# A change to a kernel

A Trainium2 kernel in raw Bass. Each change is traced through the code before it is run; then its result is given, and at the end why.

## The inputs

From the reference program:

~~~python
kernel_name = 'mk_macaron_d1_jaxref_r8_84b541'
_drawn_inputs = setup_inputs
def setup_inputs(seed: int=0):
    np.random.seed(seed)
    _w = jnp.asarray
    def _L0_attn_setup():
        import jax, jax.numpy as jnp
        import numpy as np
        B, T, C = (64, 32, 128)
        N_HEAD, HEAD_SIZE, KV_RANK = (16, 64, 128)
        BLOCK_SIZE = 32
        key = jax.random.key(seed)
        ks = jax.random.split(key, 5)
        HD = N_HEAD * HEAD_SIZE
        def init(k, shape):
            fan_in = shape[0]
            bound = 1.0 / np.sqrt(fan_in)
            return jax.random.uniform(k, shape, jnp.float32, -bound, bound)
        return {'x': jax.random.normal(ks[0], (B, T, C), jnp.float32), 'w_kv_down': init(ks[1], (C, KV_RANK)), 'w_kv_up': init(ks[2], (KV_RANK, 2 * HD)), 'w_q': init(ks[3], (C, HD)), 'w_out': init(ks[4], (HD, C))}
    _L0_attn_in = _L0_attn_setup()
    def _L0_ffn_setup():
        import jax, jax.numpy as jnp
        import numpy as np
        import math
        MAX_NORM = 0.95
        CURVATURE = 1.0
        TOP_K = 2
        EPS = 1e-07
        def _project_to_ball(x):
            norm = jnp.clip(jnp.linalg.norm(x, axis=-1, keepdims=True), EPS, None)
            scale = jnp.where(norm > MAX_NORM, MAX_NORM / norm, jnp.ones_like(norm))
            return x * scale
        key = jax.random.key(seed)
        ks = jax.random.split(key, 8)
        B, N, D, E, F = (2, 256, 128, 8, 512)
        x = jax.random.normal(ks[0], (B, N, D), dtype=jnp.float32)
        c = jax.random.normal(ks[1], (E, D), dtype=jnp.float32)
        centroids = c / jnp.linalg.norm(c, axis=-1, keepdims=True) * 0.5
        Wp = jax.random.normal(ks[2], (D, D), dtype=jnp.float32) * 0.02
        bp = jnp.zeros((D,), dtype=jnp.float32)
        W1 = jax.random.normal(ks[3], (E, D, F), dtype=jnp.float32) * 0.02
        b1 = jnp.zeros((E, F), dtype=jnp.float32)
        W2 = jax.random.normal(ks[4], (E, F, D), dtype=jnp.float32) * 0.02
        b2 = jnp.zeros((E, D), dtype=jnp.float32)
        return {'x': x, 'centroids': centroids, 'Wp': Wp, 'bp': bp, 'W1': W1, 'b1': b1, 'W2': W2, 'b2': b2}
    _L0_ffn_in = _L0_ffn_setup()
    _d = {'L0_attn_x': _L0_attn_in['x'], 'L0_attn_w_kv_down': _L0_attn_in['w_kv_down'], 'L0_attn_w_kv_up': _L0_attn_in['w_kv_up'], 'L0_attn_w_q': _L0_attn_in['w_q'], 'L0_attn_w_out': _L0_attn_in['w_out'], 'L0_ffn_centroids': _L0_ffn_in['centroids'], 'L0_ffn_Wp': _L0_ffn_in['Wp'], 'L0_ffn_bp': _L0_ffn_in['bp'], 'L0_ffn_W1': _L0_ffn_in['W1'], 'L0_ffn_b1': _L0_ffn_in['b1'], 'L0_ffn_W2': _L0_ffn_in['W2'], 'L0_ffn_b2': _L0_ffn_in['b2']}
    _x0 = _d['L0_attn_x']
    _d['L0_attn_x'] = jax.random.normal(jax.random.fold_in(jax.random.key(seed), 1), (16, 256, 128), dtype=_x0.dtype)
    del _x0
    return _d
def setup_inputs(seed=0):
    import zlib
    import numpy as np
    out = dict(_drawn_inputs(seed))
    spreads = {'L0_ffn_bp': (0.0, 0.1), 'L0_ffn_b1': (0.0, 0.44), 'L0_ffn_b2': (0.0, 0.1)}
    factors = {'L0_attn_w_q': 7.938}
    for name, (base, spread) in spreads.items():
        noise = np.random.default_rng([zlib.crc32(name.encode()), seed]).standard_normal(out[name].shape)
        drawn = base * np.exp(spread * noise) if base else spread * noise
        out[name] = jnp.asarray(drawn.astype(out[name].dtype))
    for name, factor in factors.items():
        out[name] = (out[name] * factor).astype(out[name].dtype)
    return out
~~~

## The kernel

This version passes the check below. Parts that the changes do not touch are left out, as marked.

~~~python
import concourse.bass as bass
from concourse import mybir
from contextlib import ExitStack
F32 = mybir.dt.float32
F32R = mybir.dt.float32r
BF16 = mybir.dt.bfloat16
ALU = mybir.AluOpType
ACT = mybir.ActivationFunctionType
AX = mybir.AxisListType
P = 128
CREDIT = 2
def macaron_block(nc, x, w_down, wq_t, wuk_t, wuv_t, w_out, centroids, wp_t, wp, bp, w1, b1, w2, b2, out):
    BATCH, SEQ, D = x.shape
    HD, HEADS, _ = wq_t.shape
    E, FC = w1.shape[1], w1.shape[2] // P
    TOKENS = BATCH * SEQ
    TILES = TOKENS // P
    QT = SEQ // P
    WT = 8
    WIDE = WT * P
    PASSES = TOKENS // WIDE
    STEPS = E * FC
    UNITS = BATCH * HEADS
    LN_EPS, BALL_EPS, MAX_NORM, MAX_SQ = 1e-5, 1e-7, 0.95, 0.99
    HALF = 512
    R_COLS = D + E
    PC = QT * (QT + 1) // 2 * P
    assert QT == 2 and WIDE == 2 * HALF and FC == 4
    ctx = ExitStack()
    with ctx:
        def sb(name, shape, dt=F32):
            return ctx.enter_context(nc.sbuf_tensor(name, shape, dt))
        def sem(name):
            return ctx.enter_context(nc.semaphore(name))
# ... lines 35 to 40 left out
        w2_hi = sb("w2_hi", [P, E, FC * D], F32R)
        w2_lo = sb("w2_lo", [P, E, FC * D], F32R)
# ... lines 43 to 46 left out
        ring_hi = sb("ring_hi", [P, 2, WIDE], F32R)
        ring_lo = sb("ring_lo", [P, 2, WIDE], F32R)
# ... lines 49 to 56 left out
        comb_dram = nc.dram_tensor("comb_dram", (E * WT, P), F32).ap()
# ... lines 58 to 81 left out
        def part(k, n=1):
            return big[:, k * WIDE:(k + n) * WIDE]
# ... lines 84 to 89 left out
        TE = WT * E
# ... lines 91 to 99 left out
        at = 2 * SEQ
# ... lines 101 to 105 left out
        pair = [ctx.enter_context(nc.psum_tensor(f"pair{k}", [P, 2 * HALF], F32)) for k in range(4)]
        h_ps = pair[0:2]
        y_ps = pair[2:4]
        bank = [pair[k // 2][:, (k % 2) * HALF:(k % 2 + 1) * HALF] for k in range(8)]
# ... lines 110 to 119 left out
        acc_done = sem("acc_done")
        xt_ready = sem("xt_ready")
        prep_mm = sem("prep_mm")
        route_mm = sem("route_mm")
        lat_mm = sem("lat_mm")
        l1_done = sem("l1_done")
        l2_done = sem("l2_done")
        combT_mm = sem("combT_mm")
        accT_done = sem("accT_done")
        q_done = sem("q_done")
        s_done = sem("s_done")
        t_done = sem("t_done")
        z_done = sem("z_done")
# ... lines 133 to 146 left out
        w_done = sem("w_done")
        rw_done = sem("rw_done")
        r_done = sem("r_done")
# ... lines 150 to 152 left out
        lo_done = sem("lo_done")
        one_done = sem("one_done")
# ... lines 155 to 163 left out
        def did(n):
            return n + CREDIT
        block = ctx.enter_context(nc.Block())
        SMALL = 7 * 16
        CONSTS = 9
        W_CHUNKS = 8
        HH = HEADS // 2
        AB = 4
        PARTS = WT // QT
        LN_SEQ, LN_PART = PASSES, PASSES + BATCH
        LN_PASS = (0, LN_PART + PARTS - 1)
        AHEAD = 2 * FC
        STEP_STATS, STEP_NORM, STEP_T, STEP_XLO, STEP_R = 8, 10, 13, 14, (17, 19)
        STEP_SQ, STEP_ARGS, STEP_NEAR, STEP_SECOND, STEP_WEIGHTS, STEP_COMB = 20, 22, 23, 24, 26, 29
        AB_STEP = (9, 13, 17, 21)
        SEQ_STATS, SEQ_NORM, SEQ_T, SEQ_XLO = 22, 23, 25, 26
        PART_STATS, PART_NORM, PART_T, PART_XLO = ([3 * j + k for j in range(PARTS)] for k in (1, 2, 3, 4))
        DVE_CHUNKS, POOL_CHUNKS = (0, 1, 2, 4, 6), (3, 5, 7)
        W_ORDER = [(k % 2, k // 2) for k in range(W_CHUNKS)]
        def last_sequence(b0):
            return isinstance(b0, int) and b0 == BATCH - 1
        def slot_job(stage, b0, i):
            if last_sequence(b0):
                at = (PART_STATS, PART_NORM, PART_T, PART_XLO)[stage]
                return (LN_PART + at.index(i), at.index(i), at.index(i)) if i in at else None
            return (LN_SEQ + b0 + 1, b0 + 1, 0) if i == (3, 5, 6, 7)[stage] else None
        def weight_chunk(k):
            layer, pair_of = W_ORDER[k]
            cols = slice(pair_of * WIDE, (pair_of + 1) * WIDE)
            return [w[:].rearrange("p e n -> p (e n)")[:, cols] for w in ((w1_hi, w1_lo), (w2_hi, w2_lo))[layer]]
        def run_slots(eng, slot):
            for i in range(-4, HEADS + 1):
                slot(0, i, lambda u: u >= 0, i > 0)
            with eng.Fori(1, BATCH - 1) as b:
                for i in range(1, HEADS + 1):
                    slot(b, i, lambda u: True, True)
            for i in range(1, HEADS + 4):
                slot(BATCH - 1, i, lambda u: u < HEADS, True)
        def run_passes(eng, rest_of_pass, f):
            with eng.Fori(0, PASSES - 1) as t:
                rest_of_pass(f, t, True)
            rest_of_pass(f, PASSES - 1, False)
        @block.sync
        def _(sp):
            x_t, out_t = (a.rearrange("b (q p) d -> p (b q) d", p=P) for a in (x, out))
            sp.dma_start(x_tok[:, 0:WT, :], x_t[:, 0:WT, :]).then_inc(x_loaded0, 16)
            for k, (layer, pair_of) in enumerate(W_ORDER):
                if k >= 6:
                    sp.wait_ge(w_done, did(k - 5))
                src = (w1, w2)[layer].rearrange("p e n -> p (e n)")[:, pair_of * WIDE:(pair_of + 1) * WIDE]
                sp.dma_start(stage[k], src).then_inc(staged[k], 16)
            sp.dma_start(x_tok[:, WT:TILES, :], x_t[:, WT:TILES, :]).then_inc(x_loaded, 16)
            def spread_comb(p):
                ready, in_dram = sp.snap(did(p + 1)), sp.snap(16 * (p + 1))
                read = sp.snap(16 * (E // 2) * p + CREDIT)
                free = [sp.snap(did(p * E + e - 1)) for e in range(E)]
                sp.wait_ge(combT_done, ready)
                for k in range(2):
                    sp.wait_ge(comb_loaded[k], read)
                sp.dma_start(comb_dram, comb_T).then_inc(comb_stored, 16)
                sp.wait_ge(comb_stored, in_dram)
                rows = comb_dram.rearrange("(e t) p -> e (t p)", e=E)
                for e in range(E):
                    sp.wait_ge(one_done, free[e])
                    sp.dma_start(comb_b[:, e % 2, :], rows[e:e + 1, :].broadcast_to([P, WIDE])) \
                        .then_inc(comb_loaded[e % 2], 16)
            for k in range(2):
                sp.sem_inc(comb_loaded[k], CREDIT)
            sp.wait_ge(w_done, did(len(DVE_CHUNKS)))
            sp.wait_ge(wp_done, did(len(POOL_CHUNKS)))
            with sp.Fori(0, 2 * PASSES) as p:
                spread_comb(p)
            def store(t):
                sp.wait_ge(xup_done, did(PASSES + t + 1))
                sp.dma_start(out_t[:, t * WT:(t + 1) * WT, :], x_tok[:, t * WT:(t + 1) * WT, :]).then_inc(stored, 16)
            for t in range(PASSES):
                store(t)
            sp.wait_ge(stored, 16 * PASSES)
# ... lines 242 to 260 left out
            def power(dst, src, which):
                n = src.shape[-1]
                return nc.gpsimd.tensor_tensor(dst, src, powers[0:src.shape[0], which:which + 1].broadcast_to([src.shape[0], n]),
                                               ALU.pow)
            def ln_power(n, tiles):
                pool.wait_ge(ln_in, did(n + 1))
                power(rstd[:, 0:tiles], var_eps[:, 0:tiles], 0).then_inc(ln_root, 1)
            def norm_power(p):
                pool.wait_ge(norm_in, did(1 + p + 1))
                power(tok_s[:, 1, :], tok_s[:, 7, :], 0).then_inc(norm_root, 1)
            def arg_power(p):
                pool.wait_ge(arg_in, did(p + 1))
                power(tok_2[:, 2, :, :].rearrange("p a b -> p (a b)"), tok_2[:, 1, :, :].rearrange("p a b -> p (a b)"), 1) \
                    .then_inc(arg_root, 1)
            def split_weights(k):
                pool.wait_ge(wsplit_hi, did(k + 1))
                hi, lo = weight_chunk(k)
                nc.gpsimd.tensor_tensor(lo, stage[k], hi.bitcast(F32), ALU.subtract).then_inc(wp_done, 1)
            def add(p, e):
                pool.wait_ge(one_done, did(p * E + e + 1))
                nc.gpsimd.tensor_tensor(y_acc, y_acc, y_one, ALU.add).then_inc(acc_done, 1)
                pool.wait_ge(acc_done, did(p * (E - 1) + e))
            def rest_of_pass(f, t, prepare):
                p = f * PASSES + t
                for e in range(1, E):
                    add(p, e)
                    if prepare and e == 1:
                        ln_power(LN_PASS[f] + t + 1, WT)
                    if prepare and e == 4:
                        norm_power(p + 1)
                    if prepare and e == 5:
                        arg_power(p + 1)
                    if f == 0 and not prepare and e == 4:
                        ln_power(LN_SEQ, QT)
# ... lines 295 to 309 left out
                ln_power(LN_PART + j, QT)
            norm_power(PASSES)
            arg_power(PASSES)
            run_passes(pool, rest_of_pass, 1)
        @block.tensor
        def _(pe):
            for own in (xt_ready, prep_mm, route_mm, lat_mm, l1_done, l2_done, combT_mm, accT_done, q_done,
                        s_done, t_done, z_done, o_done, oT_done):
                pe.sem_inc(own, CREDIT)
            pe.wait_ge(consts_ready, CONSTS)
            def transpose_x(n, dst, tiles, at=0):
                pe.wait_ge(norm_done, did(n + 1))
                for i in range(tiles):
                    last = nc.tensor.transpose(dst[:, i * P:(i + 1) * P], xn[:, at + i, :], ident[:])
                last.then_inc(xt_ready, 1)
            def prepare_router():
                pe.wait_ge(small_loaded, SMALL)
                pe.wait_ge(rw_done, did(1))
                nc.tensor.transpose(bank[5][:, 0:E], cent, ident[0:E, 0:E]).then_inc(prep_mm, 1)
                pe.wait_ge(rw_done, did(2))
                nc.tensor.matmul(bank[4][:, 0:E], ones[:].broadcast_to([P, P]), cent_sq[:], start=True, stop=True)
                nc.tensor.matmul(bank[4][:, P:P + E], wp_t_sb, cent_t[:], start=True, stop=True)
                bp_wide = bp_col[:].broadcast_to([P, P])
                nc.tensor.matmul(bank[4][:, 2 * P:3 * P], bp_wide, ident[:], start=True, stop=True)
                nc.tensor.matmul(bank[4][:, 3 * P:3 * P + E], bp_wide, cent_t[:], start=True, stop=True) \
                    .then_inc(prep_mm, 1)
            def route(p, half):
                for i in range(WT // 2):
                    dst = y_ps[1][:, (i // 2) * HALF + (i % 2) * R_COLS:(i // 2) * HALF + (i % 2 + 1) * R_COLS]
                    n = half * (WT // 2) + i
                    last = nc.tensor.matmul(dst, xT[:, n * P:(n + 1) * P], router_w[:], start=True, stop=True)
                last.then_inc(route_mm, 1)
            def prepare_ab(k, dst):
                pe.wait_ge(ab_staged, 16 * 4 * (k // 2 + 1))
                at = k % 2 * HD
                for h in range(HH):
                    last = nc.tensor.matmul(dst[:, h * D:(h + 1) * D], work[at:at + HD, h * D:(h + 1) * D],
                                            work[at:at + HD, WIDE + h * D:WIDE + (h + 1) * D], start=True, stop=True)
                last.then_inc(prep_mm, 1)
            def layer1(f, t, s):
                e, c = s // FC, s % FC
                pe.wait_ge(gelu_done, did((f * PASSES + t) * STEPS + s - 1))
                w_hi, w_lo = (w[:, e, c * P:(c + 1) * P] for w in (w1_hi, w1_lo))
                dst = h_ps[s % 2]
                for w, m, first, end in ((w_hi, xhi, True, False), (w_hi, xlo, False, False), (w_lo, xhi, False, True)):
                    for j in range(2):
                        last = nc.tensor.matmul(dst[:, j * HALF:(j + 1) * HALF], w,
                                                m[:, bass.ds(t * WIDE + j * HALF, HALF)], start=first, stop=end)
                last.then_inc(l1_done, 1)
            def layer2(p, s):
                e, c = s // FC, s % FC
                pe.wait_ge(gelu_done, did(p * STEPS + s + 1))
                if c == 0:
                    pe.wait_ge(one_done, did(p * E + e - 1))
                w_hi, w_lo = (w[:, e, c * D:(c + 1) * D] for w in (w2_hi, w2_lo))
                for n, (w, m) in enumerate(((w_hi, ring_hi), (w_lo, ring_hi), (w_hi, ring_lo))):
                    if n == 2:
                        pe.wait_ge(lo_done, did(p * STEPS + s + 1))
                    for j in range(2):
                        last = nc.tensor.matmul(y_ps[e % 2][:, j * HALF:(j + 1) * HALF], w, m[:, s % 2, j * HALF:(j + 1) * HALF],
                                                start=c == 0 and n == 0, stop=c == FC - 1 and n == 2)
                last.then_inc(l2_done, 1)
            def transpose_comb(dst):
                nc.tensor.transpose(dst[0:E * WT, 0:P], comb_next[:].rearrange("p e t -> p (e t)"), ident[:]) \
                    .then_inc(combT_mm, 1)
            def transpose_sum(p, dst):
                pe.wait_ge(acc_done, did((p + 1) * (E - 1)))
                for i in range(WT):
                    last = nc.tensor.transpose(dst[:, i * P:(i + 1) * P], y_acc[:, i * P:(i + 1) * P], ident[:])
                last.then_inc(accT_done, 1)
            def rest_of_pass(f, t, prepare):
                p = f * PASSES + t
                ab = f == 0 and not prepare
                n_ln = LN_PASS[f] + t + 1
                for s in range(AHEAD, STEPS):
                    e, spare = s // FC, y_ps[(s // FC + 1) % 2]
                    busy = (STEP_T,) + STEP_R + (STEP_COMB,) if prepare else AB_STEP + (SEQ_T,) if ab else ()
                    if s in busy:
                        pe.wait_ge(one_done, did(p * E + e))
                    if prepare and s == STEP_COMB:
                        pe.wait_ge(comb_ready, did(p + 2))
                    if s < STEPS - 1:
                        layer1(f, t, s + 1)
                    elif prepare:
                        layer1(f, t + 1, 0)
                    if s in busy:
                        if ab and s == SEQ_T:
                            transpose_x(LN_SEQ, spare, QT)
                        elif ab:
                            prepare_ab(AB_STEP.index(s), spare)
                        elif s == STEP_T:
                            transpose_x(n_ln, spare, WT)
                        elif s in STEP_R:
                            half = STEP_R.index(s)
                            pe.wait_ge(xlo_done, did(n_ln + 1))
                            pe.wait_ge(r_done, did(2 * (p + 1) + half))
                            route(p + 1, half)
                        else:
                            transpose_comb(spare)
                    if prepare and s == (STEP_T // FC + 1) * FC:
                        pe.wait_ge(xlo_done, did(n_ln + 1))
                    if prepare and s == (STEP_R[1] // FC + 1) * FC:
                        pe.wait_ge(r_done, did(2 * (p + 2)))
                    if ab and s - 3 in AB_STEP:
                        pe.wait_ge(w_done, did(len(DVE_CHUNKS) + AB_STEP.index(s - 3) + 1))
                    if ab and s - 3 == SEQ_T:
                        pe.wait_ge(xlo_done, did(LN_SEQ + 1))
                    layer2(p, s)
                if not prepare:
                    return
                for s in range(AHEAD):
                    layer1(f, t + 1, s + 1)
                    if s == 0:
                        pe.wait_ge(combT_done, did(p + 2))
                    if s == 1:
                        transpose_sum(p, y_ps[1])
                    if s == FC:
                        pe.wait_ge(xup_done, did(p + 1))
                    layer2(p + 1, s)
            def latent(dst, b, token_major):
                if not token_major:
                    nc.tensor.matmul(dst, w_down_sb[:], xT[:, 0:SEQ], start=True, stop=True).then_inc(lat_mm, 1)
                else:
                    for i in range(QT):
                        last = nc.tensor.matmul(dst[:, i * P:(i + 1) * P], xT[:, i * P:(i + 1) * P], w_down_sb[:],
                                                start=True, stop=True)
                    last.then_inc(lat_mm, 1)
            def attention_slot(b0, i, live, prepare):
                def unit(u):
                    return b0 * HEADS + u, u % HEADS, b0 + u // HEADS
# ... lines 440 to 500 left out
                if live(i - 1):
# ... lines 502 to 508 left out
                    nc.tensor.matmul(o_bank[:, 0:SEQ], b_hi[:, h, :], z_lo, start=False, stop=False)
                    nc.tensor.matmul(o_bank[:, 0:SEQ], b_lo[:, h, :], z_hi, start=False, stop=last).then_inc(o_done, 1)
            def begin(f):
                n_ln = LN_PASS[f]
                if f == 0:
                    transpose_x(0, y_ps[1], WT)
                    prepare_router()
                    pe.wait_ge(xlo_done, did(1))
                    pe.wait_ge(w_done, did(1))
                else:
                    pe.wait_ge(oev_done, did(BATCH))
                layer1(f, 0, 0)
                if f == 1:
                    pe.wait_ge(exp_done, did(UNITS))
                layer1(f, 0, 1)
                if f == 0:
                    pe.wait_ge(rw_done, did(3))
                else:
                    pe.wait_ge(xres_done, did(BATCH))
                route(f * PASSES, 0)
                pe.wait_ge(r_done, did(2 * f * PASSES + 1))
                route(f * PASSES, 1)
                for s in range(AHEAD):
                    if 0 < s < AHEAD - 1:
                        layer1(f, 0, s + 1)
                    if s == 0 and f == 0:
                        pe.wait_ge(w_done, did(2))
                    if s == 0 and f == 1:
                        pe.wait_ge(pt_done, did(UNITS))
                    if s == FC:
                        pe.wait_ge(r_done, did(2 * (f * PASSES + 1)))
                    if s == AHEAD - 1:
                        pe.wait_ge(comb_ready, did(f * PASSES + 1))
                        transpose_comb(h_ps[AHEAD % 2])
                        if f == 0:
                            pe.wait_ge(w_done, did(3))
                        pe.wait_ge(combT_done, did(f * PASSES + 1))
                        layer1(f, 0, AHEAD)
                    layer2(f * PASSES, s)
            begin(0)
            pe.wait_ge(w_done, did(len(DVE_CHUNKS)))
            pe.wait_ge(wp_done, did(len(POOL_CHUNKS)))
            run_passes(pe, rest_of_pass, 0)
            latent(s_bank[0][:, 0:SEQ], 0, False)
            latent(s_bank[1][:, 0:SEQ], 0, True)
            transpose_sum(PASSES - 1, y_ps[0])
            pe.wait_ge(xup_done, did(PASSES))
            run_slots(pe, attention_slot)
            begin(1)
# ... lines 558 to 560 left out
        def _(act):
            for own in (xhi_done, gelu_done, exp_done, pt_done, zhi_done, wsplit_hi):
                act.sem_inc(own, CREDIT)
            A = nc.scalar.activation
            def copy_x(n, src, col, cols, at=0):
                act.wait_ge(xt_ready, did(n + 1))
                A(xhi[:, bass.ds(col, cols)], src, ACT.Copy)
                A(xT[:, at:at + cols], src, ACT.Copy).then_inc(xhi_done, 1)
            def split_weights(k):
                act.wait_ge(staged[k], 16)
                A(weight_chunk(k)[0], stage[k], ACT.Copy).then_inc(wsplit_hi, 1)
            def load_ab(weights):
                for j, w in enumerate(weights):
                    for hh in range(2):
                        act.dma_start(work[hh * HD:(hh + 1) * HD, j * WIDE:(j + 1) * WIDE].rearrange("p (h d) -> p h d", d=D),
                                      w[:, hh * HH:(hh + 1) * HH, :]).then_inc(ab_staged, 16)
            def split_ab(k, src):
                act.wait_ge(prep_mm, did(2 + k + 1))
                dst = (a_hi, b_hi)[k // 2][:, (k % 2) * HH:(k % 2 + 1) * HH, :].rearrange("p h d -> p (h d)")
                A(dst, src, ACT.Copy, scale=(HD ** -0.5, 1.0)[k // 2]).then_inc(wsplit_hi, 1)
            def step(p, s):
                e, c = s // FC, s % FC
                n = p * STEPS + s
                act.wait_ge(l1_done, did(n + 1))
                act.wait_ge(lo_done, did(n - 1))
                A(h_ring[:, s % 2, :], h_ps[s % 2][:], ACT.Gelu, bias=b1_sb[:, e, c:c + 1])
                act.wait_ge(l2_done, did(n - 1))
                A(ring_hi[:, s % 2, :], h_ps[s % 2][:], ACT.Gelu, bias=b1_sb[:, e, c:c + 1]).then_inc(gelu_done, 1)
            def rest_of_pass(f, t, prepare):
                p = f * PASSES + t
                ab = f == 0 and not prepare
                for s in range(AHEAD, STEPS):
                    step(p, s)
                    spare = y_ps[(s // FC + 1) % 2]
                    if prepare and s == STEP_T:
                        copy_x(LN_PASS[f] + t + 1, spare[:], (t + 1) * WIDE, WIDE)
                    if ab and s - 1 in AB_STEP:
                        split_ab(AB_STEP.index(s - 1), spare[:])
                        if s - 1 == AB_STEP[1]:
                            load_ab((wuv_t, w_out))
                    if ab and s == SEQ_T:
                        copy_x(LN_SEQ, spare[:, 0:SEQ], 0, SEQ)
                if prepare:
                    for s in range(AHEAD):
                        step(p + 1, s)
            def attention_slot(b0, i, live, prepare):
                def unit(u):
                    return b0 * HEADS + u
                if live(i - 1):
                    n, k = unit(i - 1), (i - 1) % 2
                    act.wait_ge(z_done, did(n + 1))
                    act.wait_ge(o_done, did(n - 1))
                    A(ring_hi[:, k, 0:SEQ], z_bank[k][:, 0:SEQ], ACT.Copy).then_inc(zhi_done, 1)
                job = slot_job(3, b0, i) if prepare else None
                if job:
                    copy_x(job[0], z_bank[(i - 1) % 2][:, SEQ:2 * SEQ], job[1] * SEQ, SEQ, job[2] * SEQ)
                if live(i + 1):
                    n, k = unit(i + 1), (i + 1) % 2
                    act.wait_ge(t_done, did(n + 1))
                    act.wait_ge(z_done, did(n - 1))
                    A(pt_ring[k], t_bank[k][:, 0:PC], ACT.Copy).then_inc(pt_done, 1)
                if live(i + 3):
                    n, k = unit(i + 3), (i + 3) % 2
                    act.wait_ge(max_done, did(n + 1))
                    act.wait_ge(t_done, did(n - 1))
                    A(p_ring[k][:, 0:P], s_bank[k][:, 0:P], ACT.Exp, bias=neg_max[:, k, 0:1], accum_out=row_sum[:, k, 0:1])
# ... lines 627 to 645 left out
        def _(dve):
# ... lines 647 to 650 left out
            V = nc.vector
            PASS_LINKS, SEQ_LINKS = 34, 2
            links = [0, 0]
            before_moe, before_attention = [0, 0], [0]
            def link(instruction):
                links[1] = links[1] + 1
                instruction.then_inc(dve_chain, 1)
                dve.wait_ge(dve_chain, did(links[0] + links[1]))
            def ln_stats(tile, tiles):
                for i in range(tiles):
                    last = V.bn_stats(stats[:, i, :], x_flat[:, bass.ds((tile + i) * D, D)])
                link(last)
                V.tensor_copy(after_wait[:], stats[:, 0, 0:1])
                for i in range(tiles):
                    last = V.bn_aggr(mean_var[:, i, :], stats[:, i, :])
                link(last)
                V.tensor_scalar(var_eps[:, 0:tiles], mean_var[:, 0:tiles, 1], LN_EPS, None, ALU.add).then_inc(ln_in, 1)
            def ln_apply(n, tile, tiles, at=0):
                dve.wait_ge(ln_root, did(n + 1))
                for i in range(tiles):
                    last = V.tensor_scalar(xn[:, at + i, :], x_flat[:, bass.ds((tile + i) * D, D)], mean_var[:, i, 0:1],
                                           rstd[:, i:i + 1], ALU.subtract, ALU.mult)
                last.then_inc(norm_done, 1)
            def x_lo(n, src, col, cols):
                dve.wait_ge(xhi_done, did(n + 1))
                V.tensor_tensor(xlo[:, bass.ds(col, cols)], src, xhi[:, bass.ds(col, cols)].bitcast(F32), ALU.subtract) \
                    .then_inc(xlo_done, 1)
            def per_token(v):
                return v.unsqueeze(2).broadcast_to([P, WT, E])
            def per_expert(v):
                return v.unsqueeze(1).broadcast_to([P, WT, E])
            def route_evacuate(p, half):
                dve.wait_ge(route_mm, did(2 * p + half + 1))
                got = y_ps[1][:].rearrange("p (b c) -> p b c", b=2)[:, :, 0:2 * R_COLS] \
                    .rearrange("p b (t c) -> p b t c", t=2)
                n = WT // 2
                r = xn[:, half * n:(half + 1) * n, :].rearrange("p (b t) d -> p b t d", b=2)
                d = r_dot[:, half * n:(half + 1) * n, :].rearrange("p (b t) e -> p b t e", b=2)
                for b in range(2):
                    V.tensor_tensor(r[:, b, :, :], got[:, b, :, 0:D], router_b[:, 0:D].unsqueeze(1).broadcast_to([P, 2, D]), ALU.add)
                    last = V.tensor_tensor(d[:, b, :, :], got[:, b, :, D:R_COLS],
                                           router_b[:, D:R_COLS].unsqueeze(1).broadcast_to([P, 2, E]), ALU.add)
                last.then_inc(r_done, 1)
            n2, root, scale, xn2, one_m, m_1, k_1, n2_clip = (tok_s[:, k, :] for k in range(8))
            def route_norms(p):
                dve.wait_ge(r_done, did(2 * (p + 1)))
                link(V.tensor_tensor(xn, xn, xn, ALU.mult))
                link(V.tensor_reduce(n2, xn, AX.X, ALU.add))
                V.tensor_scalar(n2_clip, n2, BALL_EPS * BALL_EPS, None, ALU.max).then_inc(norm_in, 1)
            def route_args(p):
                dve.wait_ge(norm_root, did(1 + p + 1))
                link(V.tensor_scalar(scale, root, MAX_NORM, 1.0, ALU.mult, ALU.min))
                V.tensor_tensor(dot, r_dot[:], per_token(scale), ALU.mult)
                link(V.tensor_tensor(xn2, scale, scale, ALU.mult))
                link(V.tensor_tensor(xn2, xn2, n2, ALU.mult))
                link(V.tensor_scalar(xn2, xn2, MAX_SQ, None, ALU.min))
                V.scalar_tensor_tensor(arg, dot, -2.0, per_expert(cn2[:, 0, :]), ALU.mult, ALU.add)
                link(V.tensor_scalar(one_m, xn2, -1.0, 1.0, ALU.mult, ALU.add))
                V.tensor_tensor(arg, arg, per_token(xn2), ALU.add)
                link(V.tensor_tensor(den, per_expert(cn2[:, 1, :]), per_token(one_m), ALU.mult))
                link(V.tensor_scalar(den, den, BALL_EPS, None, ALU.add))
                link(V.reciprocal(den, den))
                link(V.scalar_tensor_tensor(arg, arg, 0.0, den, ALU.max, ALU.mult))
                link(V.tensor_scalar(arg, arg, 2.0, 1.0, ALU.mult, ALU.add))
                link(V.tensor_scalar(arg, arg, 1.0 + BALL_EPS, None, ALU.max))
            def nearest(sel, values, least):
                link(V.tensor_reduce(least, values, AX.X, ALU.min))
                link(V.tensor_tensor(tmp, values, per_token(least), ALU.is_equal))
                link(V.tensor_tensor(tmp, tmp, per_expert(rank[:]), ALU.mult))
                link(V.tensor_reduce(k_1, tmp, AX.X, ALU.max))
                link(V.tensor_tensor(sel, tmp, per_token(k_1), ALU.is_equal))
            def route_second():
                link(V.scalar_tensor_tensor(den, sel1, 1e30, arg, ALU.mult, ALU.add))
                nearest(sel2, den, tok_2[:, 0, 1, :])
                link(V.tensor_scalar(tok_2[:, 1, :, :], tok_2[:, 0, :, :], 1.0, None, ALU.add))
                V.scalar_tensor_tensor(tok_2[:, 1, :, :], tok_2[:, 0, :, :], -1.0, tok_2[:, 1, :, :], ALU.add, ALU.mult) \
                    .then_inc(arg_in, 1)
            def route_weights(p):
                dve.wait_ge(arg_root, did(p + 1))
                link(V.tensor_tensor(tok_2[:, 0, :, :], tok_2[:, 0, :, :], tok_2[:, 2, :, :], ALU.add))
                link(V.reciprocal(m_1, tok_2[:, 0, 1, :]))
                link(V.tensor_tensor(m_1, m_1, tok_2[:, 0, 0, :], ALU.mult))
                link(V.tensor_scalar(k_1, m_1, 1.0, None, ALU.add))
                link(V.reciprocal(k_1, k_1))
                link(V.tensor_tensor(m_1, m_1, k_1, ALU.mult))
                V.tensor_tensor(sel1, sel1, per_token(k_1), ALU.mult)
                link(V.tensor_tensor(sel2, sel2, per_token(m_1), ALU.mult))
                V.tensor_tensor(comb_next[:].rearrange("p e t -> p t e"), sel1, sel2, ALU.add).then_inc(comb_ready, 1)
# ... lines 739 to 755 left out
            def split_weights(k):
                dve.wait_ge(wsplit_hi, did(k + 1))
                hi, lo = weight_chunk(k)
                V.tensor_tensor(lo, stage[k], hi.bitcast(F32), ALU.subtract).then_inc(w_done, 1)
            def split_ab(k, src):
                dve.wait_ge(wsplit_hi, did(W_CHUNKS + k + 1))
                hi, lo = (w[:, (k % 2) * HH:(k % 2 + 1) * HH, :].rearrange("p h d -> p (h d)")
                          for w in ((a_hi, a_lo), (b_hi, b_lo))[k // 2])
                V.scalar_tensor_tensor(lo, src, (HD ** -0.5, 1.0)[k // 2], hi.bitcast(F32),
                                       ALU.mult, ALU.subtract).then_inc(w_done, 1)
            def lo_of_step(p, s):
                n = p * STEPS + s
                dve.wait_ge(gelu_done, did(n + 1))
                dve.wait_ge(l2_done, did(n - 1))
                V.tensor_tensor(ring_lo[:, s % 2, :], h_ring[:, s % 2, :], ring_hi[:, s % 2, :].bitcast(F32),
                                ALU.subtract).then_inc(lo_done, 1)
            def fold(p, e):
                dve.wait_ge(l2_done, did(p * STEPS + (e + 1) * FC))
                dve.wait_ge(comb_loaded[e % 2], 16 * (p * (E // 2) + e // 2 + 1) + CREDIT)
                if e > 1:
                    dve.wait_ge(acc_done, did(p * (E - 1) + e - 1))
                V.scalar_tensor_tensor(y_acc if e == 0 else y_one, y_ps[e % 2][:], b2_sb[:, e:e + 1], comb_b[:, e % 2, :],
                                       ALU.add, ALU.mult).then_inc(one_done, 1)
            def comb_evacuate(p, src):
                dve.wait_ge(combT_mm, did(p + 1))
                V.tensor_copy(comb_T, src[0:E * WT, 0:P]).then_inc(combT_done, 1)
            def update_x(p, t, src):
                dve.wait_ge(accT_done, did(p + 1))
                here = x_flat[:, bass.ds(t * WIDE, WIDE)]
                V.scalar_tensor_tensor(here, src, 0.5, here, ALU.mult, ALU.add).then_inc(xup_done, 1)
            def rest_of_pass(f, t, prepare):
                p = f * PASSES + t
# ... lines 788 to 790 left out
                for s in range(AHEAD, STEPS):
# ... lines 792 to 795 left out
                    if prepare:
# ... lines 797 to 799 left out
                            ln_stats((t + 1) * WT, WT)
                        if s == STEP_NORM:
                            ln_apply(n_ln, (t + 1) * WT, WT)
                        if s == STEP_XLO:
                            x_lo(n_ln, spare[:], (t + 1) * WIDE, WIDE)
                        if s in STEP_R:
                            route_evacuate(p + 1, STEP_R.index(s))
                        if s == STEP_SQ:
                            route_norms(p + 1)
                        if s == STEP_ARGS:
                            route_args(p + 1)
                        if s == STEP_NEAR:
                            nearest(sel1, arg, tok_2[:, 0, 0, :])
                        if s == STEP_SECOND:
                            route_second()
                        if s == STEP_WEIGHTS:
                            route_weights(p + 1)
                        if s == STEP_COMB:
                            dve.wait_ge(comb_stored, 16 * (p + 1))
                            comb_evacuate(p + 1, spare)
                    if ab:
                        if s - 2 in AB_STEP:
                            split_ab(AB_STEP.index(s - 2), spare[:])
                        if s == SEQ_STATS:
                            ln_stats(0, QT)
                        if s == SEQ_NORM:
                            ln_apply(LN_SEQ, 0, QT)
                        if s == SEQ_XLO:
                            x_lo(LN_SEQ, spare[:, 0:SEQ], 0, SEQ)
                assert links[1] == (PASS_LINKS if prepare else SEQ_LINKS if ab else 0), links
                if prepare:
                    for s in range(AHEAD):
                        lo_of_step(p + 1, s)
                        if s == 0:
                            fold(p, E - 1)
                        if s == 1:
                            update_x(p, t, y_ps[1][:])
                        if s == FC:
                            fold(p + 1, 0)
                else:
                    if ab:
                        latent_evacuate(0, s_bank[0][:, 0:SEQ], 0)
# ... lines 842 to 846 left out
            def begin(f):
                p = f * PASSES
                if f == 0:
                    dve.wait_ge(x_loaded0, 16)
                    ln_stats(0, WT)
                    ln_apply(0, 0, WT)
                    prepare_router()
                    x_lo(0, y_ps[1][:], 0, WIDE)
                    split_weights(0)
                    split_weights(1)
                for half in range(2):
                    route_evacuate(p, half)
                route_norms(p)
                lo_of_step(p, 0)
                route_args(p)
                lo_of_step(p, 1)
                nearest(sel1, arg, tok_2[:, 0, 0, :])
                if f == 0:
                    split_weights(2)
                lo_of_step(p, 2)
                route_second()
                lo_of_step(p, 3)
                if f == 0:
                    split_weights(4)
                lo_of_step(p, 4)
                route_weights(p)
                lo_of_step(p, 5)
                if f == 0:
                    split_weights(6)
                lo_of_step(p, 6)
                if f == 1:
                    dve.wait_ge(comb_stored, 16 * p)
                comb_evacuate(p, h_ps[AHEAD % 2])
                lo_of_step(p, 7)
                if f == 0:
                    dve.wait_ge(wp_done, did(len(POOL_CHUNKS)))
                fold(p, 0)
            def latent_evacuate(b, src, token_major):
                dve.wait_ge(lat_mm, did(2 * b + 1 + token_major))
                dst = lat_next[:].rearrange("p q d -> p (q d)") if token_major else lat_T[:, bass.ds(b * SEQ, SEQ)]
                V.tensor_copy(dst, src).then_inc(lat_done, 1)
            def attention_slot(b0, i, live, prepare):
                def unit(u):
                    return b0 * HEADS + u, b0 + u // HEADS
# ... lines 891 to 955 left out
_OUT = (16, 256, 128)
def kernel(**inputs):
# ... lines 958 to 962 left out
    C = a["L0_attn_x"].shape[-1]
    E, _, F = a["L0_ffn_W1"].shape
    HD = 64
    HEADS = a["L0_attn_w_q"].shape[1] // HD
# ... lines 967 to 986 left out
    for name, v in laid.items():
        v = _np.ascontiguousarray(v)
        arrays[f"in_{name}"] = v
        args.append(nc.dram_tensor(f"in_{name}", v.shape, _mybir.dt.from_np(v.dtype), kind="ExternalInput").ap())
    out = nc.dram_tensor("out", _OUT, _mybir.dt.float32, kind="ExternalOutput").ap()
# ... lines 992 to 995 left out
~~~

## The check

Each version is built for the chip and then run in the instruction-level simulator with its race detector on. The run must end, and the outputs must be finite and agree with the reference within bounds. A version can fail by a data race, a semaphore race, a deadlock, NaN or inf, wrong values, a read of memory that it has not written, or a refusal by the build. The simulator fills memory that was never written with NaN and refuses most reads of bytes that still belong to an earlier tile.

## Change 1, to the kernel above

~~~diff
--- before.py
+++ after.py
@@ -123,6 +123,7 @@
         route_mm = sem("route_mm")
         lat_mm = sem("lat_mm")
         l1_done = sem("l1_done")
+        hi_used = sem("hi_used")
         l2_done = sem("l2_done")
         combT_mm = sem("combT_mm")
         accT_done = sem("accT_done")
@@ -173,10 +174,11 @@
         LN_SEQ, LN_PART = PASSES, PASSES + BATCH
         LN_PASS = (0, LN_PART + PARTS - 1)
         AHEAD = 2 * FC
-        STEP_STATS, STEP_NORM, STEP_T, STEP_XLO, STEP_R = 8, 10, 13, 14, (17, 19)
-        STEP_SQ, STEP_ARGS, STEP_NEAR, STEP_SECOND, STEP_WEIGHTS, STEP_COMB = 20, 22, 23, 24, 26, 29
-        AB_STEP = (9, 13, 17, 21)
-        SEQ_STATS, SEQ_NORM, SEQ_T, SEQ_XLO = 22, 23, 25, 26
+        STEP_STATS, STEP_NORM, STEP_T, STEP_XLO, STEP_R = 9, 11, 14, 15, (18, 22)
+        STEP_SQ, STEP_ARGS, STEP_NEAR, STEP_SECOND, STEP_WEIGHTS, STEP_COMB = 23, 25, 26, 27, 29, 31
+        AB_STEP = (10, 14, 18, 22)
+        SEQ_STATS, SEQ_NORM, SEQ_T, SEQ_XLO = 22, 24, 26, 27
+        STEP_SUM, STEP_UPDATE = 2, 3
         PART_STATS, PART_NORM, PART_T, PART_XLO = ([3 * j + k for j in range(PARTS)] for k in (1, 2, 3, 4))
         DVE_CHUNKS, POOL_CHUNKS = (0, 1, 2, 4, 6), (3, 5, 7)
         W_ORDER = [(k % 2, k // 2) for k in range(W_CHUNKS)]
@@ -313,7 +315,7 @@
             run_passes(pool, rest_of_pass, 1)
         @block.tensor
         def _(pe):
-            for own in (xt_ready, prep_mm, route_mm, lat_mm, l1_done, l2_done, combT_mm, accT_done, q_done,
+            for own in (xt_ready, prep_mm, route_mm, lat_mm, l1_done, hi_used, l2_done, combT_mm, accT_done, q_done,
                         s_done, t_done, z_done, o_done, oT_done):
                 pe.sem_inc(own, CREDIT)
             pe.wait_ge(consts_ready, CONSTS)
@@ -356,18 +358,23 @@
                         last = nc.tensor.matmul(dst[:, j * HALF:(j + 1) * HALF], w,
                                                 m[:, bass.ds(t * WIDE + j * HALF, HALF)], start=first, stop=end)
                 last.then_inc(l1_done, 1)
-            def layer2(p, s):
+            def layer2_hi(p, s):
                 e, c = s // FC, s % FC
                 pe.wait_ge(gelu_done, did(p * STEPS + s + 1))
                 if c == 0:
                     pe.wait_ge(one_done, did(p * E + e - 1))
-                w_hi, w_lo = (w[:, e, c * D:(c + 1) * D] for w in (w2_hi, w2_lo))
-                for n, (w, m) in enumerate(((w_hi, ring_hi), (w_lo, ring_hi), (w_hi, ring_lo))):
-                    if n == 2:
-                        pe.wait_ge(lo_done, did(p * STEPS + s + 1))
+                for n, w in enumerate((w2_hi, w2_lo)):
                     for j in range(2):
-                        last = nc.tensor.matmul(y_ps[e % 2][:, j * HALF:(j + 1) * HALF], w, m[:, s % 2, j * HALF:(j + 1) * HALF],
-                                                start=c == 0 and n == 0, stop=c == FC - 1 and n == 2)
+                        last = nc.tensor.matmul(y_ps[e % 2][:, j * HALF:(j + 1) * HALF], w[:, e, c * D:(c + 1) * D],
+                                                ring_hi[:, s % 2, j * HALF:(j + 1) * HALF],
+                                                start=c == 0 and n == 0, stop=False)
+                last.then_inc(hi_used, 1)
+            def layer2_lo(p, s):
+                e, c = s // FC, s % FC
+                pe.wait_ge(lo_done, did(p * STEPS + s + 1))
+                for j in range(2):
+                    last = nc.tensor.matmul(y_ps[e % 2][:, j * HALF:(j + 1) * HALF], w2_hi[:, e, c * D:(c + 1) * D],
+                                            ring_lo[:, s % 2, j * HALF:(j + 1) * HALF], start=False, stop=c == FC - 1)
                 last.then_inc(l2_done, 1)
             def transpose_comb(dst):
                 nc.tensor.transpose(dst[0:E * WT, 0:P], comb_next[:].rearrange("p e t -> p (e t)"), ident[:]) \
@@ -410,22 +417,28 @@
                         pe.wait_ge(xlo_done, did(n_ln + 1))
                     if prepare and s == (STEP_R[1] // FC + 1) * FC:
                         pe.wait_ge(r_done, did(2 * (p + 2)))
-                    if ab and s - 3 in AB_STEP:
-                        pe.wait_ge(w_done, did(len(DVE_CHUNKS) + AB_STEP.index(s - 3) + 1))
-                    if ab and s - 3 == SEQ_T:
+                    if ab and s - 2 in AB_STEP:
+                        pe.wait_ge(w_done, did(len(DVE_CHUNKS) + AB_STEP.index(s - 2) + 1))
+                    if ab and s - 2 == SEQ_T:
                         pe.wait_ge(xlo_done, did(LN_SEQ + 1))
-                    layer2(p, s)
+                    layer2_hi(p, s)
+                    layer2_lo(p, s - 1)
                 if not prepare:
+                    layer2_lo(p, STEPS - 1)
                     return
                 for s in range(AHEAD):
                     layer1(f, t + 1, s + 1)
                     if s == 0:
                         pe.wait_ge(combT_done, did(p + 2))
-                    if s == 1:
+                    if s == STEP_SUM:
                         transpose_sum(p, y_ps[1])
                     if s == FC:
                         pe.wait_ge(xup_done, did(p + 1))
-                    layer2(p + 1, s)
+                    layer2_hi(p + 1, s)
+                    if s > 0:
+                        layer2_lo(p + 1, s - 1)
+                    else:
+                        layer2_lo(p, STEPS - 1)
             def latent(dst, b, token_major):
                 if not token_major:
                     nc.tensor.matmul(dst, w_down_sb[:], xT[:, 0:SEQ], start=True, stop=True).then_inc(lat_mm, 1)
@@ -544,7 +557,9 @@
                             pe.wait_ge(w_done, did(3))
                         pe.wait_ge(combT_done, did(f * PASSES + 1))
                         layer1(f, 0, AHEAD)
-                    layer2(f * PASSES, s)
+                    layer2_hi(f * PASSES, s)
+                    if s > 0:
+                        layer2_lo(f * PASSES, s - 1)
             begin(0)
             pe.wait_ge(w_done, did(len(DVE_CHUNKS)))
             pe.wait_ge(wp_done, did(len(POOL_CHUNKS)))
@@ -584,7 +599,7 @@
                 act.wait_ge(l1_done, did(n + 1))
                 act.wait_ge(lo_done, did(n - 1))
                 A(h_ring[:, s % 2, :], h_ps[s % 2][:], ACT.Gelu, bias=b1_sb[:, e, c:c + 1])
-                act.wait_ge(l2_done, did(n - 1))
+                act.wait_ge(hi_used, did(n - 1))
                 A(ring_hi[:, s % 2, :], h_ps[s % 2][:], ACT.Gelu, bias=b1_sb[:, e, c:c + 1]).then_inc(gelu_done, 1)
             def rest_of_pass(f, t, prepare):
                 p = f * PASSES + t
@@ -594,9 +609,9 @@
                     spare = y_ps[(s // FC + 1) % 2]
                     if prepare and s == STEP_T:
                         copy_x(LN_PASS[f] + t + 1, spare[:], (t + 1) * WIDE, WIDE)
-                    if ab and s - 1 in AB_STEP:
-                        split_ab(AB_STEP.index(s - 1), spare[:])
-                        if s - 1 == AB_STEP[1]:
+                    if ab and s in AB_STEP:
+                        split_ab(AB_STEP.index(s), spare[:])
+                        if s == AB_STEP[1]:
                             load_ab((wuv_t, w_out))
                     if ab and s == SEQ_T:
                         copy_x(LN_SEQ, spare[:, 0:SEQ], 0, SEQ)
@@ -818,8 +833,8 @@
                             dve.wait_ge(comb_stored, 16 * (p + 1))
                             comb_evacuate(p + 1, spare)
                     if ab:
-                        if s - 2 in AB_STEP:
-                            split_ab(AB_STEP.index(s - 2), spare[:])
+                        if s - 1 in AB_STEP:
+                            split_ab(AB_STEP.index(s - 1), spare[:])
                         if s == SEQ_STATS:
                             ln_stats(0, QT)
                         if s == SEQ_NORM:
@@ -832,7 +847,7 @@
                         lo_of_step(p + 1, s)
                         if s == 0:
                             fold(p, E - 1)
-                        if s == 1:
+                        if s == STEP_UPDATE:
                             update_x(p, t, y_ps[1][:])
                         if s == FC:
                             fold(p + 1, 0)
~~~

### Trace

1. The diff, in order:
- New semaphore `hi_used`, credited by PE with `CREDIT` = 2.
- Step constants: T 13→14, XLO 14→15, `STEP_R` (17, 19)→(18, 22), SQ 20→23 through COMB 29→31; `AB_STEP` (10, 14, 18, 22); SEQ steps 22, 24, 26, 27; new `STEP_SUM` 2 and `STEP_UPDATE` 3.
- `layer2` becomes `layer2_hi` (ring_hi, increments `hi_used`) and `layer2_lo` (ring_lo, increments `l2_done`), with lo one step behind in `rest_of_pass`, the prepare loop and `begin`.
- ACT's second Gelu waits on `hi_used` instead of `l2_done`.
- AB jobs move: ACT to s, DVE to s-1, PE's wait to s-2.
- `transpose_sum` moves to s = 2 and `update_x` to s = 3.

2. Is every lo half issued once, in order? `begin` does hi(0); hi(1), lo(0); ...; hi(7), lo(6). `rest_of_pass` starts at 8 with hi(8), lo(7) and ends with hi(31), lo(30). With prepare, s = 0 gives hi(p+1, 0), then lo(p, 31); s = 7 gives lo(p+1, 6). Without prepare, `layer2_lo(p, STEPS - 1)` closes the pass. The `l2_done` sequence therefore stays one increment per step, in step order.

3. Does the lag damage the accumulators at an expert's edge? At s = 8, hi(8) opens expert 2 in `y_ps[0]` with `start=c == 0 and n == 0`, while lo(7) closes expert 1 in `y_ps[1]`. Pairs 2 and 3 are separate banks. The opening waits `one_done >= did(p*E + 1)`, expert 0's fold. Fold 1 waits for `l2_done` 8, which is lo(7). Sound.

4. Ring reuse. Gelu of step n writes `ring_hi[n % 2]`, last read by hi(n-2) and by DVE's lo_of_step(n-2). `hi_used >= did(n - 1)` covers hi(0..n-2); `act.wait_ge(lo_done, did(n - 1))` covers the DVE reader and also `h_ring`. `ring_lo` is rewritten after `l2_done >= did(n - 1)`, which covers lo(n-2). For n = 0 the thresholds are 1 against a credit of 2. All these waits are on increments of one engine, in order.

5. `transpose_sum` at s = 2 writes `y_ps[1]`; expert 0 is in `y_ps[0]`. It waits for `acc_done` (p+1)*7, which follows fold 7's read. Fold 7 needs lo(31), issued by PE at s = 0, so it is available. `update_x` on DVE at s = 3 comes after lo_of_step(3), which needs gelu step 3 and lo(1). layer1(3) is issued at PE's s = 2 before the transpose, and lo(1) is issued just after it. Expert 1 opens at s = 4 behind `xup_done`. No cycle.

6. `begin`, s = 7: `transpose_comb(h_ps[0])` follows hi(6)'s wait for gelu 7, so the bank has been read. DVE reaches `comb_evacuate` after lo_of_step(6), needing lo(4), issued at s = 5. PE's lo(6) comes later. No cycle here either.

7. AB steps. k = 0 at s = 10: expert 2 is in `y_ps[0]`, spare is `y_ps[1]`. ACT reads at 10, DVE at 11, PE waits `w_done` at 12 before hi(12) opens expert 3 in `y_ps[1]`. k = 3: 22, 23, wait at 24, spare `y_ps[0]`. SEQ_T: 26, 27, wait at 28, spare `y_ps[1]`. `load_ab` at s = 14 follows split_ab(1)'s wait on `prep_mm`, so PE has finished reading the first `work` contents. Ordered.

8. STEP_T = 14: expert 3 uses `y_ps[1]`, spare is `y_ps[0]`; XLO is at 15, and PE waits `xlo_done` at s = 16. STEP_COMB = 31: spare is `y_ps[0]`, `comb_ready` is awaited, and `combT_done` is awaited at s = 0 before hi(p+1, 0). Both fit their windows.

9. Do both `STEP_R` values fall in a window where the target pair is spare? `route` does not take `spare`; its destination is `dst = y_ps[1][...]`. For half 0, s = 18: expert 18 // 4 = 4 is in `y_ps[0]`, so `y_ps[1]` is free. For half 1, s = 22: expert 22 // 4 = 5, whose accumulator is `y_ps[5 % 2]` = `y_ps[1]`. The old 17 and 19 were both in expert 4.

So at s = 22, hi(20), hi(21) and lo(20) have already accumulated into `y_ps[1]`, and the four route matmuls write that same pair with `start=True`. R_COLS = 128 + 8 = 136, so 272 columns of each bank are overwritten. The Trainium skill's PSUM page says a first matmul clears the written-bits over its whole bank in the quadrants written, so the remaining 240 columns lose their partial sum at hi(22) too. Expert 5's first contributions are lost.

10. Is the evacuation of half 1 ordered against the following accumulation? After `last.then_inc(route_mm, 1)`, PE in the same step runs `layer2_hi(p, 22)`. Its wait is `gelu_done >= did(p*32 + 23)`; c = 2, so there is no `one_done` wait. Then hi(22) writes all of `y_ps[1]`. DVE's `route_evacuate(p + 1, 1)` reads `y_ps[1]` after `route_mm`. The wait that would protect that read is at `s == (STEP_R[1] // FC + 1) * FC` = (5 + 1)*4 = 24.

Could gelu_done 23 imply the evacuation? ACT's step 22 waits `lo_done >= did(n - 1)`, which is lo_of_step(20), earlier than the job at DVE's s = 22. lo(21) waits only for lo_of_step(21). No path runs from the evacuating read to hi(22): a PE write and a VectorE read meet in the same banks unordered.

11. Half 0 loses its guard as well. It is read at DVE's s = 18, and expert 5 opens in `y_ps[1]` at s = 20. The former `r_done` wait at 20 has moved to 24. hi(20) waits for fold 3 and gelu 21; the latter needs lo_of_step(18), and lo(18) needs the same. Some DVE lines of `rest_of_pass` are left out, so the exact place of lo_of_step within that iteration is not visible. Step 10 does not depend on it: even a lo_of_step(20) placed last in its iteration precedes s = 22.

12. Could a hang precede this? At s = 22 PE waits `one_done >= did(p*E + 5)`, fold 4, needing lo(19), issued at s = 20, and `r_done` for half 0. Both can be met from printed lines; the fold's exact DVE position is left out.

13. Weighing: the unordered PE write against the DVE read on `y_ps[1]` at s = 22 occurs in every prepared pass, the first included. The overwritten partial sums of expert 5 would also make values wrong on a chip; the output comparison comes last. The race detector should meet the conflict first, so the forecast is a data race on PSUM.

Verdict before the run: it fails with a data race (chance of passing: 3 in 100).

### Result

The version failed with a data race.

~~~text
PsumBankConflict: PSUM bank conflict (core 0): PE WRITE(pair3) and the earlier DVE READ(pair3) both use PSUM bank 6, partitions 0-31, and nothing orders them: the earlier instruction is DVE instruction #143 and engine PE is only synchronized with DVE instructions through #141.
Prior Instruction I-5984 : DVE TensorTensor out=[dt.float32@r_dot_set:[[64, 128], [1, 16]]] in=[dt.float32@pair3_set+128:[[1024, 128], [136, 2], [1, 8]], dt.float32@router_b_set+128:[[136, 128], [0, 2], [1, 8]]] op=AluOpType.add 
Current Instruction I-850 :  PE Matmult wait:S[one_done]>=R[PE_tmp_790] out=[dt.float32@pair3_set:[[1024, 128], [1, 512]]] in=[dt.float32r@ring_hi_set:[[2048, 128], [1, 512]], dt.float32r@w2_hi_set+2560:[[4096, 128], [1, 128]]] start_tensor_calc=True stop_tensor_calc=False tile_size=(128, 128) tile_position=(0, 0) 
~~~

## Trying a fix

Step 11 found it. Offset 2560 in `w2_hi` is expert 5, c = 0, so PE is at hi(20); DVE #143 reads half 0 into `r_dot` while PE knows only #141. Step 9's `STEP_R[1]` = 22 moved the guard to 24; both halves and guard need expert 4's window.

~~~diff
--- before.py
+++ after.py
@@ -175,5 +175,5 @@
         LN_PASS = (0, LN_PART + PARTS - 1)
         AHEAD = 2 * FC
-        STEP_STATS, STEP_NORM, STEP_T, STEP_XLO, STEP_R = 9, 11, 14, 15, (18, 22)
+        STEP_STATS, STEP_NORM, STEP_T, STEP_XLO, STEP_R = 9, 11, 14, 15, (18, 19)
         STEP_SQ, STEP_ARGS, STEP_NEAR, STEP_SECOND, STEP_WEIGHTS, STEP_COMB = 23, 25, 26, 27, 29, 31
         AB_STEP = (10, 14, 18, 22)
~~~

At 18 and 19 expert 4 uses `y_ps[0]`, and fold 3 has released `y_ps[1]`. The `r_done` wait returns to s = 20, before hi(20), and covers both reads. Half 1 waits at 19 for half 0's evacuation at 18, whose inputs PE has already issued, so no cycle appears. `STEP_SQ` = 23 still follows. The remaining risk is a second fault in the shifted schedule, where some DVE lines are left out. Chance of passing: 88 in 100.

The patched version passed the check.

The pass confirms that 18 and 19, with the guard at 20, remove the reported race, and the simulator met no second fault in the shifted schedule; no chip ran it. The guard does not stand in expert 4's window, as the try put it: it stands at s = 20, after that window and before hi(20). Nor is expert 4's window a need of the rule: each half needs a step at which its destination pair, here `y_ps[1]`, is spare and a wait for its evacuation before the next write there. The patch cures the fault and also keeps half 1 out of expert 5's live pair. It gives up the change's later place for half 1, 22, and sets the halves one step apart where the passing kernel had them two apart. The other shifted steps stand.

## Why change 1 failed

The deciding rule, from the message and the Trainium skill's PSUM page, is that two engines' accesses to one bank and quadrant must be ordered. In the passing kernel 17 and 19 both fell in expert 4, and the `r_done` wait at 20 covered both halves. On a chip an overlap raises an error and spoils data, and half 1's matmuls at 22 would overwrite expert 5's partial sums whatever the timing (not run).

The trace in hindsight. The forecast of a data race was right. Step 11 describes the reported pair and the guard moved from 20 to 24, but leaves it open, resting on the unprinted place of lo_of_step.

Step 13 rests the forecast on another conflict, at s = 22; the reported PE write comes two steps earlier, against half 0's read. Its ranking of a race before the output comparison held.

Steps 9 and 10 describe a second fault, half 1 written into expert 5's live pair and read there without a guard, which the message does not report. The patched version does not have it, since half 1 is routed at 19, inside expert 4.

To carry over. When step constants are moved in a schedule that alternates PSUM pairs, recompute for each entry which pair is spare and at which step its guarding wait falls; a wait derived from the last entry need not cover an earlier one.
